# A change to a kernel

A Trainium2 kernel in Tile for eight cores. Each change is traced through the code before it is run; then its result is given, and at the end why.

## The kernel

This version passes the check below. Parts that the changes do not touch are left out, as marked.

~~~python
import concourse.bass as bass
import concourse.tile as tile
from concourse import mybir
from concourse.masks import make_identity
BF = mybir.dt.bfloat16
F32 = mybir.dt.float32
AF = mybir.ActivationFunctionType
ALU = mybir.AluOpType
AX = mybir.AxisListType
ET = mybir.EngineType
CORES = ("core_a", "core_b", "hbm")
EPS = 1e-5
N = 16
HALF = 256
NSPLIT = 3
REP = 48
NDA = 6
SET_EXP = "natural_log_exp_and_others"
def input_shard_spec():
    return {
        "x": (CORES, None, None),
        "cond_2048": (CORES, None),
        "mask_BxSx1_fk1": (CORES, None, None),
    }
def kernel(tc: tile.TileContext, ins: dict, outs: list) -> None:
    nc = tc.nc
    engines = {ET.Activation, ET.PE, ET.DVE, ET.Pool, ET.SP}
    with (
        tc.sbuf_pool(name="keep", bufs=1) as keep,
        tc.tile_pool(name="dr", bufs=1, space=bass.MemoryType.DRAM) as dr,
        tc.psum_pool(name="ps0", bufs=1) as ps0,
    ):
        with tc.sbuf_pool(name="early", bufs=1) as early, tc.psum_pool(name="ps", bufs=8) as ps:
            with tc.manual_schedule(engines=engines):
                env = front(tc, nc, ins, keep, early, ps, ps0, dr)
        with (
            tc.sbuf_pool(name="late", bufs=1, reuse_waits="tile") as late,
            tc.psum_pool(name="ps2", bufs=1, reuse_waits="tile") as ps2,
        ):
            with tc.manual_schedule(engines=engines):
                back(tc, nc, outs[0], keep, late, ps2, ps0, dr, env)
class Env:
    pass
def front(tc, nc, ins, keep, early, ps, ps0, dr):
    V, S, G, PE, SY = nc.vector, nc.scalar, nc.gpsimd, nc.tensor, nc.sync
    def mm_tile(shape, dt=F32, name="mm"):
        return ps.tile(shape, dt, name=name, tag="mm", bufs=7)
    x_sb = early.tile([128, 4, 512], BF, name="x_sb")
    x_ap = ins["x"].rearrange("b (i p) d -> p (b i) d", p=128)
    for i in range(4):
        (SY if i % 2 == 0 else S).dma_start(out=x_sb[:, i, :], in_=x_ap[:, i, :])
    rows_a = early.tile([16, 128], BF, name="rows_a")
    def vec_rows(eng, dst, nm):
        eng.dma_start(out=dst, in_=ins[nm].rearrange("(r f) -> r f", f=128))
    def row(nm, name, eng, lo=0, hi=512):
        t = early.tile([1, hi - lo], BF, name=name)
        eng.dma_start(out=t[:], in_=ins[nm][lo:hi].rearrange("(o f) -> o f", o=1))
        return t
    def load_w(nm, eng, kt, f):
        t = early.tile([128, kt, f], BF, name="w_" + nm)
        eng.dma_start(out=t[:], in_=ins[nm].rearrange("(k p) f -> p k f", p=128))
        return t
    vec_rows(SY, rows_a[0:4, :], "L0_cond_ln_w")
    vec_rows(S, rows_a[4:8, :], "L0_cond_ln_b")
    S.preload_act_table_set(SET_EXP)
    SY.dma_start(out=rows_a[8:16, :], in_=ins["cond_2048"].rearrange("b (r f) -> (b r) f", f=128))
    wk = load_w("L0_cond_Wk", SY, 4, 512)
    kv_rows = early.tile([2, 512], BF, name="kv_rows")
    kb_rows = early.tile([2, 512], BF, name="kb_rows")
    warm = early.tile([128, 512], BF, name="warm")
# ... lines 71 to 73 left out
    mrow = early.tile([1, 512], BF, name="mrow")
    mcol_bf = early.tile([128, 4], BF, name="mcol_bf")
    G.dma_start(out=mrow[:], in_=ins["mask_BxSx1_fk1"].rearrange("b t o -> (b o) t"))
    G.dma_start(out=kb_rows[1:2, :], in_=ins["L0_cond_bk"].rearrange("(o f) -> o f", o=1))
    G.dma_start(out=mcol_bf[:], in_=ins["mask_BxSx1_fk1"].rearrange("b (i p) o -> p (b i o)", p=128))
    wv = load_w("L0_cond_Wv", SY, 4, 512)
    bvB = early.tile([128, 512], BF, name="bvB")
    SY.dma_start(out=bvB[:], in_=ins["L0_cond_bv"][0:512].partition_broadcast(128))
    wq = load_w("L0_cond_Wq", SY, 4, 512)
    convw = early.tile([128, 8, 4], BF, name="convw")
    SY.dma_start(out=convw[:], in_=ins["L1_cond_conv_w"].rearrange("(e p) j -> p e j", p=128))
# ... lines 85 to 88 left out
    rows_b = early.tile([nb, 128], BF, name="rows_b")
# ... lines 90 to 93 left out
    for nm, _ in row_specs:
        vec_rows(SY, rows_b[off_b[nm][0]:off_b[nm][1], :], nm)
    wemb = load_w("L0_cond_W_emb", SY, 8, 1024)
    boB = early.tile([128, 512], BF, name="boB")
    SY.dma_start(out=boB[:], in_=ins["L0_cond_b_out"][0:512].partition_broadcast(128))
    wout0 = load_w("L0_cond_W_out", SY, 4, 512)
    alog = early.tile([128, 8, N], BF, name="alog")
    SY.dma_start(out=alog[:], in_=ins["L1_cond_A_log"].rearrange("(e p) n -> p e n", p=128))
    dtw_n = early.tile([128, 8, 64], BF, name="dtw_n")
    SY.dma_start(out=dtw_n[:], in_=ins["L1_cond_dt_proj_w"].rearrange("(e p) r -> p e r", p=128))
    dtwT = keep.tile([97, 1024], BF, name="dtwT")
    V.memset(dtwT[64:96, :], 0.0)
    SY.dma_start(out=dtwT[96:97, :], in_=ins["L1_cond_dt_proj_b"].rearrange("(o f) -> o f", o=1))
    gate_row = early.tile([1, 512], BF, name="gate_row")
    SY.dma_start(out=gate_row[:], in_=ins["L1_cond_ada_b"][1024:1536].rearrange("(o f) -> o f", o=1))
    adaT = early.tile([128, 8, 1024], BF, name="adaT")
    adaG = early.tile([128, 8, 512], BF, name="adaG")
    SY.dma_start_transpose(out=adaT[:], in_=ins["L1_cond_ada_w"][0:1024, :])
    SY.dma_start_transpose(out=adaG[:], in_=ins["L1_cond_ada_w"][1024:1536, :])
    winT = keep.tile([128, 4, 2048], BF, name="winT")
    SY.dma_start_transpose(out=winT[:, :, 0:1024], in_=ins["L1_cond_in_proj_w"][0:1024, :])
    xpT = keep.tile([128, 8, 96], BF, name="xpT")
    SY.dma_start_transpose(out=xpT[:], in_=ins["L1_cond_x_proj_w"][:, :])
    SY.dma_start_transpose(out=winT[:, :, 1024:2048], in_=ins["L1_cond_in_proj_w"][1024:2048, :])
    ident = keep.tile([128, 128], BF, name="ident")
    make_identity(nc, ident[:])
    nhalf = keep.tile([128, 4], F32, name="nhalf")
    V.memset(nhalf[:], -0.5)
    eps_c = keep.tile([128, 1], F32, name="eps_c")
    V.memset(eps_c[:], EPS)
    ones_row = early.tile([1, 128], BF, name="ones_row")
    V.memset(ones_row[:], 1.0)
    ind2 = early.tile([128, 2], BF, name="ind2")
# ... lines 127 to 129 left out
    att_bd = early.tile([128, 4, 128], BF, name="att_bd")
    G.memset(att_bd[:], 0.0)
    mcol = early.tile([128, 4], F32, name="mcol")
    G.tensor_copy(out=mcol[:], in_=mcol_bf[:])
    G.tensor_scalar(out=kv_rows[0:1, :], in0=mrow[:], scalar1=-1.0, scalar2=1.0e6, op0=ALU.add, op1=ALU.mult)
    xin = keep.tile([128, 8, 515], BF, name="xin")
    G.memset(xin[:, :, 0:3], 0.0)
    xd = keep.tile([97, 512], BF, name="xd")
    G.memset(xd[96:97, :], 1.0)
    pw = ps0.tile([128, 512], F32, name="pw", tag="acc", bufs=1)
    def fill(n):
        for _ in range(n):
            PE.matmul(pw[:], lhsT=warm[:, 0:128], rhs=warm[:], start=True, stop=True)
    fill(10)
    def stats(src, name):
        st = early.tile([128, 6], F32, name=name + "_st", tag="st", bufs=4)
        V.bn_stats(out=st[:], in_=src)
        mv = early.tile([128, 2], F32, name=name + "_mv", tag="mv", bufs=8)
        V.bn_aggr(out=mv[:], in_=st[:])
        return mv
    def stats_many(srcs, name):
        sts = [early.tile([128, 6], F32, name=f"{name}_st", tag="st", bufs=4) for _ in srcs]
        for st, src in zip(sts, srcs):
            V.bn_stats(out=st[:], in_=src)
        mvs = [early.tile([128, 2], F32, name=f"{name}_mv", tag="mv", bufs=8) for _ in srcs]
        for st, mv in zip(sts, mvs):
            V.bn_aggr(out=mv[:], in_=st[:])
        return mvs
    def rstd_act(mv, name):
        r = early.tile([128, 1], F32, name=name + "_r", tag="rstd", bufs=8)
        S.activation(out=r[:], in_=mv[:, 1:2], func=AF.Ln, bias=eps_c[:])
        S.activation(out=r[:], in_=r[:], func=AF.Exp, scale=-0.5)
        return r
    def rstd_pool(mv, name):
        r = early.tile([128, 1], F32, name=name + "_r", tag="rstd", bufs=8)
        V.tensor_scalar_add(out=mv[:, 1:2], in0=mv[:, 1:2], scalar1=EPS)
        G.tensor_tensor(out=r[:], in0=mv[:, 1:2], in1=nhalf[:, 0:1], op=ALU.pow)
        return r
    def hat(dst, src, mv, r):
        V.tensor_scalar(out=dst, in0=src, scalar1=mv[:, 0:1], scalar2=r[:], op0=ALU.subtract, op1=ALU.mult)
    def hat_act(dst, src, mv, r, eng=G):
        nmr = early.tile([128, 1], F32, name="nmr", tag="nmr", bufs=2)
        eng.tensor_scalar(out=nmr[:], in0=mv[:, 0:1], scalar1=r[:], scalar2=-1.0, op0=ALU.mult, op1=ALU.mult)
        S.activation(out=dst, in_=src, func=AF.Identity, scale=r[:], bias=nmr[:])
    xhat = early.tile([128, 4, 512], BF, name="xhat", tag="t2")
    xnT = early.tile([128, 4, 512], BF, name="xnT")
    pend = []
    for i in range(4):
        mv = stats(x_sb[:, i, :], f"ln1_{i}")
        pend.append((mv, rstd_act(mv, f"ln1_{i}")))
        if i == 1:
            hat(xhat[:, 0, :], x_sb[:, 0, :], *pend[0])
        if i >= 2:
            hat_act(xhat[:, i - 1, :], x_sb[:, i - 1, :], *pend[i - 1], V)
    hat(xhat[:, 3, :], x_sb[:, 3, :], *pend[3])
    pa = mm_tile([128, 16], BF, name="pa")
    PE.transpose(out=pa[:], in_=rows_a[:], identity=ident[0:16, 0:16])
    cols_a = keep.tile([128, 16], F32, name="cols_a")
    S.copy(out=cols_a[:], in_=pa[:])
    pts = [mm_tile([128, 512], BF, name="pt") for k in range(4)]
    for i in range(4):
        for k in range(4):
            PE.transpose(out=pts[k][:, i * 128:(i + 1) * 128], in_=xhat[:, i, k * 128:(k + 1) * 128], identity=ident[:])
        fill(3 if i < 3 else 4)
    for k in range(4):
        if k % 2 == 0:
            S.activation(out=xnT[:, k, :], in_=pts[k][:], func=AF.Identity, scale=cols_a[:, k:k + 1], bias=cols_a[:, 4 + k:5 + k])
        else:
            V.tensor_scalar(out=xnT[:, k, :], in0=pts[k][:], scalar1=cols_a[:, k:k + 1], scalar2=cols_a[:, 4 + k:5 + k],
                            op0=ALU.mult, op1=ALU.add)
    cnd = cols_a[:, 8:16]
    sg = keep.tile([128, 8], F32, name="sg")
    S.activation(out=sg[:], in_=cnd, func=AF.Exp, scale=-1.0)
    V.tensor_scalar_add(out=sg[:], in0=sg[:], scalar1=1.0)
    V.reciprocal(out=sg[:], in_=sg[:])
    sc_bf = keep.tile([128, 8], BF, name="sc_bf")
    V.tensor_tensor(out=sc_bf[:], in0=cnd, in1=sg[:], op=ALU.mult)
    dw = keep.tile([128, 8, 4, 128], BF, name="dw")
    dD = keep.tile([128, 8, 128], BF, name="dD")
    def conv_diag(e):
        G.tensor_tensor(out=dw[:, e], in0=ident[:].unsqueeze(1).to_broadcast([128, 4, 128]),
                        in1=convw[:, e, :].unsqueeze(2).to_broadcast([128, 4, 128]), op=ALU.mult)
    ek = early.tile([128, 4, 512], BF, name="ek", tag="t1")
    ksum = keep.tile([128, 4], F32, name="ksum")
    for j in range(4):
        pk = mm_tile([128, 512], name="pk")
        for k in range(4):
            PE.matmul(pk[:], lhsT=wk[:, k, j * 128:(j + 1) * 128], rhs=xnT[:, k, :], start=(k == 0), stop=False)
        PE.matmul(pk[:], lhsT=kb_rows[:, j * 128:(j + 1) * 128], rhs=kv_rows[:], start=False, stop=True)
        nm = early.tile([128, 1], F32, name="nm", tag="nm", bufs=4)
        V.tensor_reduce(out=nm[:], in_=pk[:], axis=AX.X, op=ALU.max, negate=True)
        S.activation(out=ek[:, j, :], in_=pk[:], func=AF.Exp, bias=nm[:], accum_out=ksum[:, j:j + 1])
    sc_rep = early.tile([128, 8, 128], BF, name="sc_rep")
    v_sb = early.tile([128, 4, 512], BF, name="v_sb", tag="t4")
    def values(i):
        pv = mm_tile([128, 512], name="pv")
        for k in range(4):
            PE.matmul(pv[:], lhsT=xnT[:, k, i * 128:(i + 1) * 128], rhs=wv[:, k, :], start=(k == 0), stop=(k == 3))
        V.tensor_tensor(out=v_sb[:, i, :], in0=pv[:], in1=bvB[:], op=ALU.add)
    ekT = early.tile([128, 4, 512], BF, name="ekT")
    def keys_t(i):
        pt = mm_tile([128, 512], BF, name="pt")
        for j in range(4):
            PE.transpose(out=pt[:, j * 128:(j + 1) * 128], in_=ek[:, j, i * 128:(i + 1) * 128], identity=ident[:])
        S.activation(out=ekT[:, i, :], in_=pt[:], func=AF.Copy, scale=mcol[:, i:i + 1])
    eq = early.tile([128, 4, 512], BF, name="eq")
    eqT = early.tile([128, 4, 512], BF, name="eqT")
    def queries(i):
        pq = mm_tile([128, 512], name="pq")
        for k in range(4):
            PE.matmul(pq[:], lhsT=xnT[:, k, i * 128:(i + 1) * 128], rhs=wq[:, k, :], start=(k == 0), stop=False)
        PE.matmul(pq[:], lhsT=ones_row[:], rhs=bq_row[:], start=False, stop=True)
        return pq
    def query_exp(i, pq):
        qm = early.tile([128, 8], F32, name="qm", tag="qm", bufs=2)
        pq3 = pq[:].rearrange("p (h d) -> p h d", d=64)
        V.tensor_reduce(out=qm[:], in_=pq3, axis=AX.X, op=ALU.max)
        qs = early.tile([128, 8, 64], F32, name="qs", tag="f32tmp", bufs=4)
        V.tensor_tensor(out=qs[:], in0=pq3, in1=qm[:].unsqueeze(2).to_broadcast([128, 8, 64]), op=ALU.subtract)
        S.activation(out=eq[:, i, :], in_=qs[:].rearrange("p h d -> p (h d)"), func=AF.Exp)
    rqs = {}
    def query_sums(hf):
        p = mm_tile([128, 2, 8], name="pqs")
        for q in range(2):
            i = 2 * hf + q
            for j in range(4):
                PE.matmul(p[:, q, 2 * j:2 * j + 2], lhsT=eqT[:, j, i * 128:(i + 1) * 128], rhs=ind2[:], start=True, stop=True)
        rq = early.tile([128, 2, 8], F32, name="rq", tag="rq", bufs=2)
        V.reciprocal(out=rq[:], in_=p[:])
        rqs[hf] = rq
    def queries_t(i):
        pt = mm_tile([128, 512], BF, name="pt")
        for j in range(4):
            PE.transpose(out=pt[:, j * 128:(j + 1) * 128], in_=eq[:, i, j * 128:(j + 1) * 128], identity=ident[:])
        S.copy(out=eqT[:, :, i * 128:(i + 1) * 128], in_=pt[:].rearrange("p (j t) -> p j t", j=4))
    for e in range(6):
        conv_diag(e)
    G.tensor_copy(out=sc_rep[:], in_=sc_bf[:].unsqueeze(2).to_broadcast([128, 8, 128]))
    for e in range(6, 8):
        conv_diag(e)
    def colb(nm, a=0, b=None):
        lo, hi = off_b[nm]
        return cols_b[:, lo + a:(hi if b is None else lo + b)]
    def g_add1(ap):
        G.tensor_scalar(out=ap, in0=ap, scalar1=1.0, scalar2=1.0, op0=ALU.add, op1=ALU.mult)
    def cond_product(w, name):
        p = mm_tile([128, 8, REP], name=name)
        for m in range(8):
            for k in range(8):
                PE.matmul(p[:, m, :], lhsT=w[:, k, m * 128:(m + 1) * 128], rhs=sc_rep[:, k, 0:REP],
                          start=(k == 0), stop=(k == 7))
        return p[:, :, 0]
    yhat = early.tile([128, 4, 512], BF, name="yhat", tag="t2")
    yns = {}
    def attend(i):
        py = mm_tile([128, 512], name="py")
        for j in range(4):
            PE.matmul(py[:, j * 128:(j + 1) * 128], lhsT=eqT[:, j, i * 128:(i + 1) * 128], rhs=att_bd[:, j, :],
                      start=True, stop=True)
        y = early.tile([128, 512], BF, name="y", tag="y", bufs=2)
        V.tensor_tensor(out=y[:].rearrange("p (h d) -> p h d", d=64), in0=py[:].rearrange("p (h d) -> p h d", d=64),
                        in1=rqs[i // 2][:, i % 2, :].unsqueeze(2).to_broadcast([128, 8, 64]), op=ALU.mult)
        ys[i] = y
    ys = {}
    def ystats(*tiles):
        mvs = stats_many([ys[i][:] for i in tiles], f"ln2_{tiles[0]}")
        for i, mv in zip(tiles, mvs):
            yns[i] = (ys[i][:], mv, rstd_pool(mv, f"ln2_{i}"))
    s2 = keep.tile([128, 4], F32, name="s2")
    b2 = keep.tile([128, 4], F32, name="b2")
    x1 = keep.tile([128, 4, 512], F32, name="x1")
    x1h = early.tile([128, 4, 512], BF, name="x1h", tag="t1")
    hT = early.tile([128, 4, 512], BF, name="hT", tag="t4")
    xn3T = keep.tile([128, 4, 512], BF, name="xn3T")
    pos, x1s = {}, {}
    def resid_start(i):
        pos[i] = mm_tile([128, 512], name="po")
        PE.matmul(pos[i][:], lhsT=ident[:], rhs=xb[:, i, :], start=True, stop=False)
    def hidden(hf):
        pt = mm_tile([128, 4, HALF], BF, name="pt")
        for k in range(4):
            for q in range(2):
                i = 2 * hf + q
                PE.transpose(out=pt[:, k, q * 128:(q + 1) * 128], in_=yhat[:, i, k * 128:(k + 1) * 128], identity=ident[:])
        for k in range(4):
            S.activation(out=hT[:, k, hf * HALF:(hf + 1) * HALF], in_=pt[:, k, :], func=AF.Silu,
                         scale=s2[:, k:k + 1], bias=b2[:, k:k + 1])
    def resid(i, now=True):
        po = pos[i]
        for k in range(4):
            PE.matmul(po[:], lhsT=hT[:, k, i * 128:(i + 1) * 128], rhs=wout0[:, k, :], start=False, stop=(k == 3))
        if now:
            resid_stats(i)
    def resid_stats(i):
        po = pos[i]
        mv = stats(po[:], f"ln3_{i}")
        x1s[i] = (mv, rstd_pool(mv, f"ln3_{i}"))
    def x1hat(i, eng):
        mv, r = x1s[i]
        if eng is V:
            hat(x1h[:, i, :], pos[i][:], mv, r)
        else:
            hat_act(x1h[:, i, :], pos[i][:], mv, r)
    def keep_x1(i):
        S.copy(out=x1[:, i, :], in_=pos[i][:])
    s3 = keep.tile([128, 4], F32, name="s3")
    b3 = keep.tile([128, 4], F32, name="b3")
    def modulate(hf):
        pt = [mm_tile([128, 2, HALF], BF, name="pt") for _ in range(2)]
        for k in range(4):
            for q in range(2):
                i = 2 * hf + q
                PE.transpose(out=pt[k % 2][:, k // 2, q * 128:(q + 1) * 128], in_=x1h[:, i, k * 128:(k + 1) * 128], identity=ident[:])
        return pt
    def modulate_evac(hf, pt, both):
        tsl = slice(hf * HALF, (hf + 1) * HALF)
        for k in range(4):
            if both and k % 2 == 0:
                S.activation(out=xn3T[:, k, tsl], in_=pt[k % 2][:, k // 2, :], func=AF.Identity, scale=s3[:, k:k + 1], bias=b3[:, k:k + 1])
            else:
                V.tensor_scalar(out=xn3T[:, k, tsl], in0=pt[k % 2][:, k // 2, :], scalar1=s3[:, k:k + 1], scalar2=b3[:, k:k + 1],
                                op0=ALU.mult, op1=ALU.add)
    gate = keep.tile([128, 512], BF, name="gate")
    def make_gate():
        pg = ps0.tile([128, 512], F32, name="pg", tag="acc", bufs=1)
        for k in range(8):
            PE.matmul(pg[:], lhsT=sc_rep[:, k, :], rhs=adaG[:, k, :], start=(k == 0), stop=False)
        PE.matmul(pg[:], lhsT=ones_row[:], rhs=gate_row[:], start=False, stop=True)
        return lambda: S.copy(out=gate[:], in_=pg[:])
    u = keep.tile([128, 8, 512], BF, name="u")
    sz = keep.tile([128, 8, 512], BF, name="sz")
    B_t = keep.tile([128, 4, N], BF, name="B_t")
    def in_proj(alloc, e2, hf, eng):
        t0 = hf * HALF
        pi = alloc([128, 2, HALF], name="pi")
        for q in range(2):
            e = 2 * e2 + q
            for k in range(4):
                PE.matmul(pi[:, q, :], lhsT=winT[:, k, e * 128:(e + 1) * 128], rhs=xn3T[:, k, t0:t0 + HALF],
                          start=(k == 0), stop=(k == 3))
        dst = xin[:, 2 * e2:2 * e2 + 2, 3 + t0:3 + t0 + HALF]
        if eng is V:
            return [("V", lambda: V.tensor_copy(out=dst, in_=pi[:]))]
        return [("S", lambda: S.copy(out=dst, in_=pi[:]))]
    def conv(alloc, e2, hf, func):
        t0 = hf * HALF
        pc = alloc([128, 2, HALF], name="pc")
        for q in range(2):
            e = 2 * e2 + q
            for j in range(4):
                PE.matmul(pc[:, q, :], lhsT=dw[:, e, j, :], rhs=xin[:, e, t0 + j:t0 + j + HALF],
                          start=(j == 0), stop=(j == 3))
        return [("S", lambda e=2 * e2 + q, q=q: S.activation(
            out=u[:, e, t0:t0 + HALF], in_=pc[:, q, :], func=func, bias=colb("L1_cond_conv_b", e, e + 1))) for q in range(2)]
    def z_proj(alloc, e2, hf, func):
        t0 = hf * HALF
        pz = alloc([128, 2, HALF], name="pz")
        for q in range(2):
            e = 2 * e2 + q
            for k in range(4):
                PE.matmul(pz[:, q, :], lhsT=winT[:, k, 1024 + e * 128:1024 + (e + 1) * 128], rhs=xn3T[:, k, t0:t0 + HALF],
                          start=(k == 0), stop=(k == 3))
        return [("S", lambda: S.activation(out=sz[:, 2 * e2:2 * e2 + 2, t0:t0 + HALF], in_=pz[:], func=func))]
    def x_proj(alloc, hf):
        t0 = hf * HALF
        px = alloc([96, HALF], name="px")
        for e in range(8):
            PE.matmul(px[:], lhsT=xpT[:, e, :], rhs=u[:, e, t0:t0 + HALF], start=(e == 0), stop=(e == 7))
        return [("V", lambda: V.tensor_copy(out=xd[0:96, t0:t0 + HALF], in_=px[:]))]
    def b_cols(alloc, hf):
        pB = alloc([128, 2, 32], BF, name="pB")
        for q in range(2):
            tb = 2 * hf + q
            PE.transpose(out=pB[:, q, :], in_=xd[64:96, tb * 128:(tb + 1) * 128], identity=ident[64:96, 64:96])
        return [("V", lambda: V.tensor_copy(out=B_t[:, 2 * hf:2 * hf + 2, :], in_=pB[:, :, 0:16]))]
    def run(fs):
        for _, f in fs:
            f()
    xb = early.tile([128, 4, 512], BF, name="xb")
    for i in range(4):
        G.tensor_tensor(out=xb[:, i, :], in0=x_sb[:, i, :], in1=boB[:], op=ALU.add)
# ... lines 411 to 420 left out
    rk = keep.tile([128, 4], F32, name="rk")
    V.reciprocal(out=rk[:], in_=ksum[:])
# ... lines 423 to 429 left out
    PE.transpose(out=pb[:], in_=rows_b[:], identity=ident[0:nb, 0:nb])
    cols_b = keep.tile([128, nb], F32, name="cols_b")
    S.copy(out=cols_b[:], in_=pb[:])
    pq2 = queries(2)
    for lo in (0, 64):
        V.tensor_tensor(out=att_bd[lo:lo + 64, :, lo:lo + 64], in0=patt[lo:lo + 64, :, lo:lo + 64],
                        in1=rk[lo:lo + 64, :].unsqueeze(2).to_broadcast([64, 4, 64]), op=ALU.mult)
    Aneg = keep.tile([128, 8, N], F32, name="Aneg")
    S.activation(out=Aneg[:], in_=alog[:], func=AF.Exp)
# ... lines 439 to 443 left out
    emb = keep.tile([128, 8], F32, name="emb")
    V.tensor_tensor(out=emb[:], in0=pe_, in1=colb("L0_cond_b_emb"), op=ALU.add)
    g_add1(emb[:, 0:4])
    G.tensor_tensor(out=s2[:], in0=emb[:, 0:4], in1=colb("L0_cond_ln2_w"), op=ALU.mult)
    G.tensor_tensor(out=b2[:], in0=emb[:, 0:4], in1=colb("L0_cond_ln2_b"), op=ALU.mult)
    G.tensor_tensor(out=b2[:], in0=b2[:], in1=emb[:, 4:8], op=ALU.add)
# ... lines 450 to 454 left out
    G.tensor_scalar(out=Aneg[:], in0=Aneg[:], scalar1=-1.0, scalar2=1.0, op0=ALU.mult, op1=ALU.mult)
    G.tensor_tensor(out=dD[:], in0=ident[:].unsqueeze(1).to_broadcast([128, 8, 128]),
                    in1=colb("L1_cond_D_param").unsqueeze(2).to_broadcast([128, 8, 128]), op=ALU.mult)
# ... lines 458 to 469 left out
        PE.transpose(out=pdw[:, e * 128:(e + 1) * 128], in_=dtw_n[:, e, :], identity=ident[:])
    x1hat(0, V)
    ada = keep.tile([128, 8], F32, name="ada")
    V.tensor_tensor(out=ada[:], in0=pad, in1=colb("L1_cond_ada_b", 0, 8), op=ALU.add)
    g_add1(ada[:, 4:8])
    G.tensor_tensor(out=s3[:], in0=ada[:, 4:8], in1=colb("L1_cond_ln_g"), op=ALU.mult)
    G.tensor_tensor(out=b3[:], in0=ada[:, 4:8], in1=colb("L1_cond_ln_b"), op=ALU.mult)
    G.tensor_tensor(out=b3[:], in0=b3[:], in1=ada[:, 0:4], op=ALU.add)
# ... lines 478 to 489 left out
    S.copy(out=dtwT[0:64, :], in_=pdw[:])
# ... lines 491 to 511 left out
    dt_sb = keep.tile([128, 8, 512], F32, name="dt_sb")
    def dt_proj(alloc, e2, hf):
        t0 = hf * HALF
        pd = alloc([128, 2, HALF], name="pd")
        for q in range(2):
            e = 2 * e2 + q
            PE.matmul(pd[:, q, :], lhsT=dtwT[:, e * 128:(e + 1) * 128], rhs=xd[:, t0:t0 + HALF], start=True, stop=True)
        return [("S", lambda: S.activation(out=dt_sb[:, 2 * e2:2 * e2 + 2, t0:t0 + HALF], in_=pd[:], func=AF.Softplus))]
    env = Env()
    env.__dict__.update({k: v for k, v in locals().items() if k != "env"})
    env.cscr = [dr.tile([N, HALF], BF, name=f"cscr{hf}") for hf in range(2)]
    SY.dma_start(out=env.cscr[0][:], in_=xd[80:96, 0:HALF])
    run(b_cols(mm_tile, 0))
    S.preload_act_table_set("softplus")
    for e2 in range(4):
        run(dt_proj(mm_tile, e2, 0))
    S.preload_act_table_set(SET_EXP)
    env.gate_evac = make_gate()
    return env
def back(tc, nc, out, keep, late, ps, ps0, dr, env):
    V, S, G, PE, SY = nc.vector, nc.scalar, nc.gpsimd, nc.tensor, nc.sync
    ident, xd, B_t, Aneg, dt_sb, u, sz, dD, gate, x1 = (
        getattr(env, k) for k in ("ident", "xd", "B_t", "Aneg", "dt_sb", "u", "sz", "dD", "gate", "x1"))
    def mm_tile(shape, dt=F32, name="mm"):
        return ps.tile(shape, dt, name=name, tag="mm", bufs=2)
    def acc_tile(shape, dt=F32, name="acc"):
        return ps0.tile(shape, dt, name=name, tag="acc", bufs=1)
    turn = [0]
    def any_tile(shape, dt=F32, name="any"):
        turn[0] += 1
        return (acc_tile if turn[0] % 2 else mm_tile)(shape, dt, name=name)
    dB = late.tile([128, 4, N, 128], BF, name="dB")
    Cb = late.tile([128, N, 512], BF, name="Cb")
    dA_bufs = [late.tile([128, 1024], F32, name=f"dA{r}") for r in range(NDA)]
    yz = late.tile([128, 8, 512], BF, name="yz")
    hl = late.tile([128, 8, N], BF, name="hl")
    cw = late.tile([128, 8, N], BF, name="cw")
    ex0 = late.tile([128, 8, N], F32, name="ex0")
    mine = late.tile([128, 4, 512], BF, name="mine")
    every = [late.tile([128, 8, 512], BF, name=f"every{g}")[:] for g in range(2)]
    every.insert(0, env.winT[:].rearrange("p k f -> p (k f)").rearrange("p (r f) -> p r f", r=8))
    E0 = 8 - NSPLIT
    woT = late.tile([128, 8, 512], BF, name="woT")
    def clear_first(b):
        G.memset(b[:].rearrange("p (n t) -> p n t", t=HALF)[:, :, 0:1], 0.0)
    def load_c(hf):
        t0 = hf * HALF
        for h in range(2):
            SY.dma_start(out=Cb[:, 8 * h:8 * h + 8, t0:t0 + HALF], in_=env.cscr[hf][8 * h:8 * h + 8, :].partition_broadcast(128))
    def diag_b(eng, tb, g):
        eng.tensor_tensor(out=dB[:, tb, 4 * g:4 * g + 4, :], in0=ident[:].unsqueeze(1).to_broadcast([128, 4, 128]),
                          in1=B_t[:, tb, 4 * g:4 * g + 4].unsqueeze(2).to_broadcast([128, 4, 128]), op=ALU.mult)
    dtuT = {}
    dtus = {}
    def make_dtu(eng, gi):
        e, t0, tl = groups[gi]
        dtu = late.tile([128, HALF], BF, name="dtu", tag="dtu", bufs=4)
        eng.tensor_tensor(out=dtu[:, 0:tl], in0=dt_sb[:, e, t0:t0 + tl], in1=u[:, e, t0:t0 + tl], op=ALU.mult)
        dtus[gi] = dtu
    def prep(gi, eng):
        e, t0, tl = groups[gi]
        dtu = dtus.pop(gi)
        ptu = mm_tile([128, HALF], BF, name="ptu")
        for q in range(tl // 128):
            PE.transpose(out=ptu[:, q * 128:(q + 1) * 128], in_=dtu[:, q * 128:(q + 1) * 128], identity=ident[:])
        t = late.tile([128, 2, 128], BF, name="dtuT", tag="dtuT", bufs=4)
        dst, src = t[:, 0:tl // 128, :], ptu[:, 0:tl].rearrange("p (a b) -> p a b", b=128)
        if eng is V:
            V.tensor_copy(out=dst, in_=src)
        else:
            S.copy(out=dst, in_=src)
        dtuT[e, t0] = t
    def carry(lo, hi):
        G.tensor_tensor(out=cw[:, lo:hi, :], in0=ex0[:, lo:hi, :], in1=hl[:, lo:hi, :], op=ALU.mult)
    def start_decay(t0):
        V.tensor_tensor(out=ex0[:], in0=Aneg[:], in1=dt_sb[:, :, t0:t0 + 1].to_broadcast([128, 8, N]), op=ALU.mult)
        S.activation(out=ex0[:], in_=ex0[:], func=AF.Exp)
    groups = [(e, 0, HALF) for e in range(8)]
    groups += [(e, HALF, HALF if e < E0 else 128) for e in range(8)]
    groups += [(e, HALF + 128, 128) for e in range(E0, 8)]
    pieces, first_piece, last_piece = [], {}, {}
    for gi, (e, t0, tl) in enumerate(groups):
        nn = 1024 // tl
        first_piece[gi] = len(pieces)
        for n0 in range(0, N, nn):
            pieces.append((gi, e, t0, tl, n0, nn))
        last_piece[gi] = len(pieces) - 1
    K = len(pieces)
    k_b = first_piece[8]
    first_small = first_piece[8 + E0]
    pbbs, hcs, pys, hs = {}, {}, {}, {}
    def prep_at(gi):
        return first_piece[gi] - 6
    def exps(k):
        gi, e, t0, tl, n0, nn = pieces[k]
        da = dA_bufs[k % NDA][:].rearrange("p (n t) -> p n t", t=tl)
        if first_small <= k < first_small + NDA:
            G.memset(da[:, :, 0:1], 0.0)
        for q in range(nn):
            S.activation(out=da[:, q, 1:tl], in_=dt_sb[:, e, t0 + 1:t0 + tl], func=AF.Exp, scale=Aneg[:, e, n0 + q:n0 + q + 1])
    def bmm(k):
        gi, e, t0, tl, n0, nn = pieces[k]
        pbb = ps.tile([128, 1024], F32, name="pbb", tag="big", bufs=2)
        pbbs[k] = pbb
        pb3 = pbb[:].rearrange("p (n t) -> p n t", t=tl)
        carry = t0 > 0
        nq = nn // 2
        tb0 = t0 // 128
        for g in range(2):
            ns = slice(g * nq, (g + 1) * nq)
            for b in reversed(range(tl // 128)):
                PE.matmul(pb3[:, ns, b * 128:(b + 1) * 128], lhsT=dtuT[e, t0][:, b, :],
                          rhs=dB[:, tb0 + b, n0 + g * nq:n0 + (g + 1) * nq, :], start=True, stop=not (carry and b == 0))
            if carry:
                PE.matmul(pb3[:, ns, 0], lhsT=ident[:], rhs=cw[:, e, n0 + g * nq:n0 + (g + 1) * nq], start=False, stop=True)
    def scan(k):
        gi, e, t0, tl, n0, nn = pieces[k]
        h = late.tile([128, 1024], BF, name="h", tag="h", bufs=6)
        V.tensor_tensor_scan(out=h[:], data0=dA_bufs[k % NDA][:], data1=pbbs.pop(k)[:], initial=0.0, op0=ALU.mult, op1=ALU.add)
        h3 = h[:].rearrange("p (n t) -> p n t", t=tl)
        hc = late.tile([128, 1024], BF, name="hc", tag="hc", bufs=4)
        hcs[k] = hc[:].rearrange("p (n t) -> p n t", t=tl)
        (V if k == K - 1 else G).tensor_tensor(out=hcs[k], in0=h3, in1=Cb[:, n0:n0 + nn, t0:t0 + tl], op=ALU.mult)
        hs[k] = h3
    def save_state(k):
        gi, e, t0, tl, n0, nn = pieces[k]
        h3 = hs.pop(k)
        if t0 + tl < 512:
            S.copy(out=hl[:, e, n0:n0 + nn], in_=h3[:, :, tl - 1])
    def ysum(k):
        gi, e, t0, tl, n0, nn = pieces[k]
        if k == first_piece[gi]:
            pys[gi] = ps.tile([128, HALF], F32, name="py", tag="py", bufs=1)
            PE.matmul(pys[gi][:, 0:tl], lhsT=dD[:, e, :], rhs=u[:, e, t0:t0 + tl], start=True, stop=False)
        py = pys[gi][:, 0:tl]
        hc = hcs.pop(k)
        for q in range(nn):
            PE.matmul(py, lhsT=ident[:], rhs=hc[:, q, :], start=False, stop=(k == last_piece[gi] and q == nn - 1))
    def gated(gi):
        e, t0, tl = groups[gi]
        V.tensor_tensor(out=yz[:, e, t0:t0 + tl], in0=pys[gi][:, 0:tl], in1=sz[:, e, t0:t0 + tl], op=ALU.mult)
    accs = {}
    def project(i, es, alloc=acc_tile):
        if i not in accs:
            accs[i] = alloc([128, 512], name="po2")
        for e in es:
            PE.matmul(accs[i][:], lhsT=yz[:, e, i * 128:(i + 1) * 128], rhs=woT[:, e, :], start=(e == 0), stop=(e == 7))
    def finish(i):
        V.tensor_tensor(out=mine[:, i, :], in0=accs.pop(i)[:], in1=x1[:, i, :], op=ALU.add)
    def gather(g, lo, nt):
        with tc.collective(replica_groups=[list(range(8))], shared_outs=[every[g]], sems=1) as cc:
            (recv,) = cc.sems
            cc.remote_dma_broadcast_einops(every[g], mine[:, lo:lo + nt, :].rearrange("p i d -> p (i d)"),
                                           remote_sem=recv, repeat="R p f -> S p R f")
            cc.wait_inc(recv, 16, acquire=[every[g]])
        for r in range(8):
            SY.dma_start(out=out[r, lo * 128:(lo + nt) * 128, :].rearrange("(i p) d -> p i d", p=128),
                         in_=every[g][:, r, :].rearrange("p (i d) -> p i d", d=512))
    def act_silu(parts, first=True, last=None):
        def f():
            if first:
                S.preload_act_table_set("silu_and_others")
            for ap in parts:
                S.activation(out=ap, in_=ap, func=AF.Silu)
            if last:
                S.preload_act_table_set(last)
        return f
    def dt_a():
        return [("S", lambda: S.preload_act_table_set("softplus"))] + [x for e2 in range(3) for x in env.dt_proj(acc_tile if e2 == 2 else mm_tile, e2, 1)]
    def dt_b():
        return [("A", f) for _, f in env.dt_proj(mm_tile, 3, 1)] + [("A", lambda: S.preload_act_table_set(SET_EXP))]
    def x_rest():
        SY.dma_start(out=env.cscr[1][:], in_=xd[80:96, HALF:512])
        load_c(1)
        return env.b_cols(mm_tile, 1)
    pe_work, act_work = {}, {}
    seq = [lambda: env.in_proj(any_tile, 0, 1, V), lambda: env.in_proj(any_tile, 1, 1, V),
           lambda: env.in_proj(any_tile, 2, 1, V), lambda: env.conv(any_tile, 0, 1, AF.Identity),
           lambda: env.in_proj(any_tile, 3, 1, V), lambda: env.conv(any_tile, 1, 1, AF.Identity),
           lambda: env.conv(any_tile, 2, 1, AF.Identity), lambda: env.conv(any_tile, 3, 1, AF.Identity),
           lambda: env.z_proj(any_tile, 1, 0, AF.Copy),
           lambda: env.z_proj(any_tile, 2, 0, AF.Copy), lambda: env.z_proj(any_tile, 3, 0, AF.Copy)]
    for i, f in enumerate(seq):
        pe_work[i] = f
    KS = len(seq) + 1
    act_work[KS] = [act_silu([sz[:, 2:8, 0:HALF], u[:, :, HALF:512]], last=SET_EXP)]
    pe_work[KS + 3] = lambda: env.x_proj(mm_tile, 1)
    pe_work[KS + 6] = dt_a
    pe_work[KS + 7] = lambda: dt_b() + x_rest()
    for i in range(4):
        pe_work[KS + 9 + i] = lambda i=i: env.z_proj(any_tile, i, 1, AF.Copy)
    act_work[k_b] = [act_silu([sz[:, :, HALF:512]], last=SET_EXP)]
    dve_work, pool_work = {}, {}
    for g in range(4):
        for q in range(2):
            (pool_work if q else dve_work).setdefault(KS + 10 + 2 * g, []).append(
                lambda g=g, q=q: diag_b(G if q else V, 2 + q, g))
    dve_work.setdefault(KS + 17, []).append(lambda: V.tensor_tensor(
        out=woT[:], in0=woT[:], in1=gate[:].unsqueeze(1).to_broadcast([128, 8, 512]), op=ALU.mult))
    act_work.setdefault(KS + 10, []).append(lambda: start_decay(HALF))
    pool_work.setdefault(k_b - 4, []).append(lambda: carry(0, 6))
    pool_work.setdefault(k_b + 6, []).append(lambda: carry(6, 8))
    act_work.setdefault(last_piece[15] - 3, []).append(lambda: start_decay(HALF + 128))
    for e in range(E0, 8):
        pool_work.setdefault(last_piece[e + 8] + 2, []).append(lambda e=e: carry(e, e + 1))
    due = {last_piece[gi] + 2: gi for gi in range(len(groups))}
    after = {}
    def at(k, *fs):
        after.setdefault(k, []).extend(fs)
    last = last_piece
    for i in range(2):
        at(last[7] + 3 + 3 * i, lambda i=i: project(i, range(0, 4)))
        at(last[7] + 4 + 3 * i, lambda i=i: project(i, range(4, 8)))
        at(last[7] + 5 + 3 * i, lambda i=i: finish(i))
    at(last[7] + 9, lambda: gather(0, 0, 2))
    at(last[12] + 3, lambda: project(2, range(0, E0)))
    for e in range(E0, 8):
        at(last[8 + e] + 2, lambda e=e: project(2, [e]))
    at(last[15] + 3, lambda: finish(2), lambda: gather(1, 2, 1))
    at(last[15] + 2, lambda: project(3, range(0, E0), mm_tile))
    for j, e in enumerate(range(E0, 7)):
        at(last[16 + j] + 2, lambda e=e: project(3, [e]))
    load_c(0)
    SY.dma_start_transpose(out=woT[:], in_=env.ins["L1_cond_out_proj_w"][:, :])
    for b in dA_bufs[0:3]:
        clear_first(b)
# ... lines 738 to 741 left out
        clear_first(b)
    for tb in range(2):
        diag_b(V, tb, 0)
    make_dtu(V, 0)
    prep(0, V)
    AH = NDA - 1
    for k in range(AH):
        exps(k)
        if k == 0:
            env.gate_evac()
    bmm(0)
    evac_act, evac = [], []
    for k in range(K + 3):
        for gi in range(1, len(groups)):
            if max(0, first_piece[gi] - 10) == k and gi:
                make_dtu(G, gi)
            if prep_at(gi) == k:
                prep(gi, S)
        if k + 1 < K:
            bmm(k + 1)
        if k == 1:
            prep(1, S)
        if 0 <= k - 2 < K:
            ysum(k - 2)
        if k + AH < K:
# ... lines 767 to 769 left out
        for f in evac_act:
            f()
        old, evac = evac, (pe_work[k]() if k in pe_work else [])
        evac_act = [f for eng, f in evac if eng == "S"]
        for eng, f in evac:
            if eng == "A":
                f()
        for f in act_work.get(k, []) + pool_work.get(k, []):
            f()
        if k < K:
            scan(k)
        for eng, f in old:
            if eng == "V":
                f()
        for f in dve_work.get(k, []):
            f()
        if k in due:
            gated(due[k])
        for f in after.get(k, []):
            f()
    project(3, [7])
    finish(3)
    gather(2, 3, 1)
~~~

## The check

Each version is built for the chip and then run in the instruction-level simulator with its race detector on. The run must end, and the outputs must be finite and agree with the reference within bounds. A version can fail by a data race, a semaphore race, a deadlock, NaN or inf, wrong values, a read of memory that it has not written, or a refusal by the build. The simulator fills memory that was never written with NaN and refuses most reads of bytes that still belong to an earlier tile. Tile gives a tile its slot at its first write; tiles of one tag take their slots in the order in which the code first writes them, while other ready work may be reordered; a deadlock over slots is found when the kernel is built.

## Change 1, to the kernel above

~~~diff
--- before.py
+++ after.py
@@ -12,6 +12,7 @@
 EPS = 1e-5
 N = 16
 HALF = 256
+TAIL = 448
 NSPLIT = 3
 REP = 48
 NDA = 6
@@ -140,7 +141,7 @@
     def fill(n):
         for _ in range(n):
             PE.matmul(pw[:], lhsT=warm[:, 0:128], rhs=warm[:], start=True, stop=True)
-    fill(10)
+    fill(11)
     def stats(src, name):
         st = early.tile([128, 6], F32, name=name + "_st", tag="st", bufs=4)
         V.bn_stats(out=st[:], in_=src)
@@ -174,14 +175,20 @@
     xhat = early.tile([128, 4, 512], BF, name="xhat", tag="t2")
     xnT = early.tile([128, 4, 512], BF, name="xnT")
     pend = []
+    for h in range(2):
+        mv = early.tile([128, 2, 2], F32, name="ln1_mv", tag="mv1", bufs=2)
+        sts = [early.tile([128, 6], F32, name="ln1_st", tag="st", bufs=4) for _ in range(2)]
+        for q in range(2):
+            V.bn_stats(out=sts[q][:], in_=x_sb[:, 2 * h + q, :])
+        for q in range(2):
+            V.bn_aggr(out=mv[:, q, :], in_=sts[q][:])
+        r = early.tile([128, 2], F32, name="ln1_r", tag="rstd1", bufs=2)
+        S.activation(out=r[:], in_=mv[:, :, 1], func=AF.Ln, bias=eps_c[:])
+        S.activation(out=r[:], in_=r[:], func=AF.Exp, scale=-0.5)
+        for q in range(2):
+            pend.append((mv[:, q, :], r[:, q:q + 1]))
     for i in range(4):
-        mv = stats(x_sb[:, i, :], f"ln1_{i}")
-        pend.append((mv, rstd_act(mv, f"ln1_{i}")))
-        if i == 1:
-            hat(xhat[:, 0, :], x_sb[:, 0, :], *pend[0])
-        if i >= 2:
-            hat_act(xhat[:, i - 1, :], x_sb[:, i - 1, :], *pend[i - 1], V)
-    hat(xhat[:, 3, :], x_sb[:, 3, :], *pend[3])
+        hat(xhat[:, i, :], x_sb[:, i, :], *pend[i])
     pa = mm_tile([128, 16], BF, name="pa")
     PE.transpose(out=pa[:], in_=rows_a[:], identity=ident[0:16, 0:16])
     cols_a = keep.tile([128, 16], F32, name="cols_a")
@@ -190,7 +197,8 @@
     for i in range(4):
         for k in range(4):
             PE.transpose(out=pts[k][:, i * 128:(i + 1) * 128], in_=xhat[:, i, k * 128:(k + 1) * 128], identity=ident[:])
-        fill(3 if i < 3 else 4)
+        if i == 3:
+            fill(3)
     for k in range(4):
         if k % 2 == 0:
             S.activation(out=xnT[:, k, :], in_=pts[k][:], func=AF.Identity, scale=cols_a[:, k:k + 1], bias=cols_a[:, 4 + k:5 + k])
@@ -546,10 +554,10 @@
     yz = late.tile([128, 8, 512], BF, name="yz")
     hl = late.tile([128, 8, N], BF, name="hl")
     cw = late.tile([128, 8, N], BF, name="cw")
-    ex0 = late.tile([128, 8, N], F32, name="ex0")
+    ex = {t0: late.tile([128, 8, N], F32, name=f"ex{t0}") for t0 in (HALF, HALF + 128, TAIL)}
     mine = late.tile([128, 4, 512], BF, name="mine")
-    every = [late.tile([128, 8, 512], BF, name=f"every{g}")[:] for g in range(2)]
-    every.insert(0, env.winT[:].rearrange("p k f -> p (k f)").rearrange("p (r f) -> p r f", r=8))
+    freed = env.winT[:].rearrange("p k f -> p (k f)")
+    every = [freed, freed[:, 0:4096], freed[:, 4096:8192], late.tile([128, 4096], BF, name="every")[:]]
     E0 = 8 - NSPLIT
     woT = late.tile([128, 8, 512], BF, name="woT")
     def clear_first(b):
@@ -565,11 +573,13 @@
     dtus = {}
     def make_dtu(eng, gi):
         e, t0, tl = groups[gi]
+        tl = max(tl, 128)
         dtu = late.tile([128, HALF], BF, name="dtu", tag="dtu", bufs=4)
         eng.tensor_tensor(out=dtu[:, 0:tl], in0=dt_sb[:, e, t0:t0 + tl], in1=u[:, e, t0:t0 + tl], op=ALU.mult)
         dtus[gi] = dtu
     def prep(gi, eng):
         e, t0, tl = groups[gi]
+        tl = max(tl, 128)
         dtu = dtus.pop(gi)
         ptu = mm_tile([128, HALF], BF, name="ptu")
         for q in range(tl // 128):
@@ -581,14 +591,19 @@
         else:
             S.copy(out=dst, in_=src)
         dtuT[e, t0] = t
-    def carry(lo, hi):
-        G.tensor_tensor(out=cw[:, lo:hi, :], in0=ex0[:, lo:hi, :], in1=hl[:, lo:hi, :], op=ALU.mult)
+        if t0 == HALF + 128:
+            dtuT[e, TAIL] = t
+    def carry(t0, lo, hi):
+        G.tensor_tensor(out=cw[:, lo:hi, :], in0=ex[t0][:, lo:hi, :], in1=hl[:, lo:hi, :], op=ALU.mult)
     def start_decay(t0):
-        V.tensor_tensor(out=ex0[:], in0=Aneg[:], in1=dt_sb[:, :, t0:t0 + 1].to_broadcast([128, 8, N]), op=ALU.mult)
-        S.activation(out=ex0[:], in_=ex0[:], func=AF.Exp)
+        lo = 0 if t0 == HALF else E0
+        x = ex[t0][:, lo:8, :]
+        V.tensor_tensor(out=x, in0=Aneg[:, lo:8, :], in1=dt_sb[:, lo:8, t0:t0 + 1].to_broadcast([128, 8 - lo, N]), op=ALU.mult)
+        S.activation(out=x, in_=x, func=AF.Exp)
     groups = [(e, 0, HALF) for e in range(8)]
     groups += [(e, HALF, HALF if e < E0 else 128) for e in range(8)]
-    groups += [(e, HALF + 128, 128) for e in range(E0, 8)]
+    groups += [(e, HALF + 128, 64) for e in range(E0, 8)]
+    groups += [(e, TAIL, 64) for e in range(E0, 8)]
     pieces, first_piece, last_piece = [], {}, {}
     for gi, (e, t0, tl) in enumerate(groups):
         nn = 1024 // tl
@@ -598,14 +613,14 @@
         last_piece[gi] = len(pieces) - 1
     K = len(pieces)
     k_b = first_piece[8]
-    first_small = first_piece[8 + E0]
+    first_small = (first_piece[8 + E0], first_piece[16])
     pbbs, hcs, pys, hs = {}, {}, {}, {}
     def prep_at(gi):
         return first_piece[gi] - 6
     def exps(k):
         gi, e, t0, tl, n0, nn = pieces[k]
         da = dA_bufs[k % NDA][:].rearrange("p (n t) -> p n t", t=tl)
-        if first_small <= k < first_small + NDA:
+        if any(f <= k < f + NDA for f in first_small):
             G.memset(da[:, :, 0:1], 0.0)
         for q in range(nn):
             S.activation(out=da[:, q, 1:tl], in_=dt_sb[:, e, t0 + 1:t0 + tl], func=AF.Exp, scale=Aneg[:, e, n0 + q:n0 + q + 1])
@@ -619,9 +634,10 @@
         tb0 = t0 // 128
         for g in range(2):
             ns = slice(g * nq, (g + 1) * nq)
-            for b in reversed(range(tl // 128)):
-                PE.matmul(pb3[:, ns, b * 128:(b + 1) * 128], lhsT=dtuT[e, t0][:, b, :],
-                          rhs=dB[:, tb0 + b, n0 + g * nq:n0 + (g + 1) * nq, :], start=True, stop=not (carry and b == 0))
+            for b in reversed(range(max(tl // 128, 1))):
+                w, c0 = min(tl, 128), t0 % 128
+                PE.matmul(pb3[:, ns, b * 128:b * 128 + w], lhsT=dtuT[e, t0][:, b, :],
+                          rhs=dB[:, tb0 + b, n0 + g * nq:n0 + (g + 1) * nq, c0:c0 + w], start=True, stop=not (carry and b == 0))
             if carry:
                 PE.matmul(pb3[:, ns, 0], lhsT=ident[:], rhs=cw[:, e, n0 + g * nq:n0 + (g + 1) * nq], start=False, stop=True)
     def scan(k):
@@ -631,17 +647,26 @@
         h3 = h[:].rearrange("p (n t) -> p n t", t=tl)
         hc = late.tile([128, 1024], BF, name="hc", tag="hc", bufs=4)
         hcs[k] = hc[:].rearrange("p (n t) -> p n t", t=tl)
-        (V if k == K - 1 else G).tensor_tensor(out=hcs[k], in0=h3, in1=Cb[:, n0:n0 + nn, t0:t0 + tl], op=ALU.mult)
         hs[k] = h3
+        if t0 == HALF + 128:
+            V.tensor_tensor(out=cw[:, e, n0:n0 + nn], in0=ex[TAIL][:, e, n0:n0 + nn], in1=h3[:, :, tl - 1], op=ALU.mult)
+        if k < K - 1:
+            times_c(k, G)
+    def times_c(k, eng):
+        gi, e, t0, tl, n0, nn = pieces[k]
+        eng.tensor_tensor(out=hcs[k], in0=hs[k], in1=Cb[:, n0:n0 + nn, t0:t0 + tl], op=ALU.mult)
     def save_state(k):
         gi, e, t0, tl, n0, nn = pieces[k]
         h3 = hs.pop(k)
-        if t0 + tl < 512:
+        if t0 + tl < 512 and tl > 64:
             S.copy(out=hl[:, e, n0:n0 + nn], in_=h3[:, :, tl - 1])
     def ysum(k):
         gi, e, t0, tl, n0, nn = pieces[k]
         if k == first_piece[gi]:
-            pys[gi] = ps.tile([128, HALF], F32, name="py", tag="py", bufs=1)
+            if gi == len(groups) - 1:
+                pys[gi] = ps.tile([128, 1024], F32, name="py_last", tag="big", bufs=2)
+            else:
+                pys[gi] = ps.tile([128, HALF], F32, name="py", tag="py", bufs=1)
             PE.matmul(pys[gi][:, 0:tl], lhsT=dD[:, e, :], rhs=u[:, e, t0:t0 + tl], start=True, stop=False)
         py = pys[gi][:, 0:tl]
         hc = hcs.pop(k)
@@ -651,22 +676,27 @@
         e, t0, tl = groups[gi]
         V.tensor_tensor(out=yz[:, e, t0:t0 + tl], in0=pys[gi][:, 0:tl], in1=sz[:, e, t0:t0 + tl], op=ALU.mult)
     accs = {}
+    spans = {0: (0, 128), 1: (128, 256), 2: (256, 384), "b": (384, TAIL), "c": (384, 512)}
     def project(i, es, alloc=acc_tile):
         if i not in accs:
             accs[i] = alloc([128, 512], name="po2")
+        lo, hi = spans[i]
         for e in es:
-            PE.matmul(accs[i][:], lhsT=yz[:, e, i * 128:(i + 1) * 128], rhs=woT[:, e, :], start=(e == 0), stop=(e == 7))
+            PE.matmul(accs[i][0:hi - lo, :], lhsT=yz[:, e, lo:hi], rhs=woT[:, e, :], start=(e == 0), stop=(e == 7))
     def finish(i):
-        V.tensor_tensor(out=mine[:, i, :], in0=accs.pop(i)[:], in1=x1[:, i, :], op=ALU.add)
-    def gather(g, lo, nt):
-        with tc.collective(replica_groups=[list(range(8))], shared_outs=[every[g]], sems=1) as cc:
+        ti, rows = (i, slice(0, 128)) if i in (0, 1, 2) else (3, slice(0, 64) if i == "b" else slice(64, 128))
+        V.tensor_tensor(out=mine[rows, ti, :], in0=accs.pop(i)[rows, :], in1=x1[rows, ti, :], op=ALU.add)
+    def gather(g, rows, lo, nt):
+        w, p0, p1 = nt * 512, rows.start, rows.stop
+        dst = every[g].rearrange("p (r f) -> p r f", r=8)[rows]
+        with tc.collective(replica_groups=[list(range(8))], shared_outs=[dst], sems=1) as cc:
             (recv,) = cc.sems
-            cc.remote_dma_broadcast_einops(every[g], mine[:, lo:lo + nt, :].rearrange("p i d -> p (i d)"),
+            cc.remote_dma_broadcast_einops(dst, mine[rows, lo:lo + nt, :].rearrange("p i d -> p (i d)"),
                                            remote_sem=recv, repeat="R p f -> S p R f")
-            cc.wait_inc(recv, 16, acquire=[every[g]])
+            cc.wait_inc(recv, 16, acquire=[dst])
         for r in range(8):
-            SY.dma_start(out=out[r, lo * 128:(lo + nt) * 128, :].rearrange("(i p) d -> p i d", p=128),
-                         in_=every[g][:, r, :].rearrange("p (i d) -> p i d", d=512))
+            o = out[r, lo * 128:(lo + nt) * 128, :] if nt > 1 else out[r, lo * 128 + p0:lo * 128 + p1, :]
+            SY.dma_start(out=o.rearrange("(i p) d -> p i d", p=p1 - p0), in_=dst[:, r, :].rearrange("p (i d) -> p i d", d=512))
     def act_silu(parts, first=True, last=None):
         def f():
             if first:
@@ -679,7 +709,9 @@
     def dt_a():
         return [("S", lambda: S.preload_act_table_set("softplus"))] + [x for e2 in range(3) for x in env.dt_proj(acc_tile if e2 == 2 else mm_tile, e2, 1)]
     def dt_b():
-        return [("A", f) for _, f in env.dt_proj(mm_tile, 3, 1)] + [("A", lambda: S.preload_act_table_set(SET_EXP))]
+        for _, f in env.dt_proj(mm_tile, 3, 1):
+            f()
+        S.preload_act_table_set(SET_EXP)
     def x_rest():
         SY.dma_start(out=env.cscr[1][:], in_=xd[80:96, HALF:512])
         load_c(1)
@@ -693,11 +725,13 @@
            lambda: env.z_proj(any_tile, 2, 0, AF.Copy), lambda: env.z_proj(any_tile, 3, 0, AF.Copy)]
     for i, f in enumerate(seq):
         pe_work[i] = f
-    KS = len(seq) + 1
+    KS = len(seq)
+    pre_work = {}
     act_work[KS] = [act_silu([sz[:, 2:8, 0:HALF], u[:, :, HALF:512]], last=SET_EXP)]
     pe_work[KS + 3] = lambda: env.x_proj(mm_tile, 1)
     pe_work[KS + 6] = dt_a
-    pe_work[KS + 7] = lambda: dt_b() + x_rest()
+    pe_work[KS + 5] = x_rest
+    pre_work[KS + 8] = [dt_b]
     for i in range(4):
         pe_work[KS + 9 + i] = lambda i=i: env.z_proj(any_tile, i, 1, AF.Copy)
     act_work[k_b] = [act_silu([sz[:, :, HALF:512]], last=SET_EXP)]
@@ -709,11 +743,12 @@
     dve_work.setdefault(KS + 17, []).append(lambda: V.tensor_tensor(
         out=woT[:], in0=woT[:], in1=gate[:].unsqueeze(1).to_broadcast([128, 8, 512]), op=ALU.mult))
     act_work.setdefault(KS + 10, []).append(lambda: start_decay(HALF))
-    pool_work.setdefault(k_b - 4, []).append(lambda: carry(0, 6))
-    pool_work.setdefault(k_b + 6, []).append(lambda: carry(6, 8))
+    pool_work.setdefault(k_b - 4, []).append(lambda: carry(HALF, 0, 6))
+    pool_work.setdefault(k_b + 6, []).append(lambda: carry(HALF, 6, 8))
     act_work.setdefault(last_piece[15] - 3, []).append(lambda: start_decay(HALF + 128))
+    act_work.setdefault(last_piece[15] - 2, []).append(lambda: start_decay(TAIL))
     for e in range(E0, 8):
-        pool_work.setdefault(last_piece[e + 8] + 2, []).append(lambda e=e: carry(e, e + 1))
+        pool_work.setdefault(last_piece[e + 8] + 2, []).append(lambda e=e: carry(HALF + 128, e, e + 1))
     due = {last_piece[gi] + 2: gi for gi in range(len(groups))}
     after = {}
     def at(k, *fs):
@@ -723,14 +758,18 @@
         at(last[7] + 3 + 3 * i, lambda i=i: project(i, range(0, 4)))
         at(last[7] + 4 + 3 * i, lambda i=i: project(i, range(4, 8)))
         at(last[7] + 5 + 3 * i, lambda i=i: finish(i))
-    at(last[7] + 9, lambda: gather(0, 0, 2))
+    full = slice(0, 128)
+    at(last[7] + 9, lambda: gather(0, full, 0, 2))
     at(last[12] + 3, lambda: project(2, range(0, E0)))
     for e in range(E0, 8):
         at(last[8 + e] + 2, lambda e=e: project(2, [e]))
-    at(last[15] + 3, lambda: finish(2), lambda: gather(1, 2, 1))
-    at(last[15] + 2, lambda: project(3, range(0, E0), mm_tile))
-    for j, e in enumerate(range(E0, 7)):
-        at(last[16 + j] + 2, lambda e=e: project(3, [e]))
+    at(last[15] + 3, lambda: finish(2), lambda: gather(1, full, 2, 1))
+    at(last[15] + 2, lambda: project("b", range(0, E0), mm_tile))
+    for j, e in enumerate(range(E0, 8)):
+        at(last[16 + j] + 2, lambda e=e: project("b", [e]))
+    at(last[18] + 1, lambda: project("c", range(0, E0)))
+    at(K - 1, lambda: times_c(K - 1, V), lambda: project("c", [E0]))
+    at(K, lambda: finish("b"), lambda: gather(2, slice(0, 64), 3, 1), lambda: project("c", [E0 + 1]))
     load_c(0)
     SY.dma_start_transpose(out=woT[:], in_=env.ins["L1_cond_out_proj_w"][:, :])
     for b in dA_bufs[0:3]:
@@ -742,8 +781,9 @@
         clear_first(b)
     for tb in range(2):
         diag_b(V, tb, 0)
-    make_dtu(V, 0)
-    prep(0, V)
+    for gi in range(3):
+        make_dtu(V, gi)
+        prep(gi, V)
     AH = NDA - 1
     for k in range(AH):
         exps(k)
@@ -752,15 +792,17 @@
     bmm(0)
     evac_act, evac = [], []
     for k in range(K + 3):
-        for gi in range(1, len(groups)):
-            if max(0, first_piece[gi] - 10) == k and gi:
+        for gi in range(3, len(groups)):
+            if groups[gi][1] == TAIL:
+                continue
+            if max(0, first_piece[gi] - 10) == k:
                 make_dtu(G, gi)
             if prep_at(gi) == k:
                 prep(gi, S)
         if k + 1 < K:
             bmm(k + 1)
-        if k == 1:
-            prep(1, S)
+        for f in pre_work.get(k, []):
+            f()
         if 0 <= k - 2 < K:
             ysum(k - 2)
         if k + AH < K:
@@ -787,6 +829,6 @@
             gated(due[k])
         for f in after.get(k, []):
             f()
-    project(3, [7])
-    finish(3)
-    gather(2, 3, 1)
+    project("c", [7])
+    finish("c")
+    gather(3, slice(64, 128), 3, 1)
~~~

### Trace

1. The diff, in order:
- `TAIL = 448` is added; `fill(10)` becomes `fill(11)`.
- ln1 statistics are paired: `mv` [128,2,2] (tag mv1), `r` [128,2] (tag rstd1); all four hats go on V; the fills between the transposes shrink.
- `ex0` becomes three `ex` tiles; `every` is two halves of `winT`, the whole of it, and one late tile.
- `make_dtu`/`prep` use width at least 128; `dtuT[e, TAIL]` aliases the 384 tile.
- `carry` takes `t0` and `start_decay` uses `ex[t0]`; the groups of 128 tokens at 384 become 64 + 64; `first_small` becomes a pair.
- `bmm` handles tl = 64; `scan` writes `cw` for the tail; `times_c` is split off; `save_state` skips tl = 64.
- The last `py` takes tag `big`; `project`/`finish`/`gather` work on spans "b" and "c".
- `dt_b` runs at once, through `pre_work`; `KS` falls from 12 to 11; `x_rest` moves to KS+5, `dt_b` to KS+8.
- The preps of groups 0 to 2 move ahead of the loop, on V; `prep(1, S)` at k == 1 goes.

2. Piece table. Groups 0–7: 4 pieces each, 0–31. Groups 8–12: 32–51. Groups 13, 14, 15 (tl 128): 52–53, 54–55, 56–57. Groups 16–18 (tl 64, nn 16): 58, 59, 60. Groups 19–21: 61, 62, 63. K = 64, as before.

3. ln1. `mv[:, q, :]` is written by `bn_aggr` for both q before `S.activation(out=r[:], in_=mv[:, :, 1] ...)`. Tag st has 4 buffers for 4 tiles; mv1 and rstd1 have 2 for 2. `pend[i]` gives `mv[:, 0:1]` and indexes `r` as a [128,1] view with `r[:]`. Every byte has a writer, and the in-order V and S work forms no ring here.

4. bmm at tl = 64. nq = 8, so 8·64 = 512 fp32 fill one bank. For 448: tb0 = 3, c0 = 64, `dB[..., 64:128]` against the whole 128-token `dtuT` tile gives tokens 448–511. The carry lands on column 0 with its bits set by the preceding matmul. The shapes agree. `exps` zeroes column 0 for pieces 58–63, one per each of six buffers.

5. PSUM banks: mm 2, big 2·2, py 1, acc 1, which is 8. `py_last` [128,1024] is the same size as `pbb`; at k = 65 its slot is that of piece 62, read by `scan(62)` at 62. Closed by that scan.

6. `gather`: `every[1]` lies in `every[0]`. The local reads of `every[0]` are by SY DMAs earlier in the code, and `shared_outs=[dst]` declares the buffer. The ready handshake sits inside the collective, whose text is not printed; nothing printed contradicts it.

7. Does dt work reach S under the right table? `pe_work[KS + 6]` = 17 runs `dt_a`; its entries are all "S", so they run at iteration 18 in `for f in evac_act`. `pre_work[KS + 8]` = 19 runs `dt_b`, then restores SET_EXP before that iteration's exps. The order holds. `x_proj` is at 14, evacuated on V at 15; `x_rest` at 16 reads `xd` after that.

8. Moving `dt_a` from 18 to 17 changes its neighbours on tag mm. Which mm tiles live between 17 and the evacuation at 18? `env.dt_proj(acc_tile if e2 == 2 else mm_tile, e2, 1)`: e2 = 0 and 1 take mm, e2 = 2 takes acc. `mm_tile` has `bufs=2`. So pd0 and pd1 hold both mm slots until the Softplus activations on S at iteration 18. (pB of 16 is evacuated on V at 17, after `scan(17)`, whose `bmm(17)` came earlier; that wait resolves.)

9. What allocates mm at iteration 18 ahead of `evac_act`? The top of the loop: `if prep_at(gi) == k: prep(gi, S)`. `prep_at(6)` = 24 − 6 = 18. So `prep(6, S)` comes first: `PE.transpose(out=ptu...)` into a third mm tile, then `S.copy(out=dst, in_=src)`. In code order S therefore has copy(ptu6), later the softplus preload, Softplus(pd0), Softplus(pd1).

10. The ring. copy(ptu6) on S waits for the transpose on PE. The transpose waits for the slot of pd0 or pd1. Those are freed only by Softplus(pd0) or Softplus(pd1), which stand behind copy(ptu6) on S. `tc.manual_schedule(engines=engines)` includes `ET.Activation` and `ET.PE`, so the written order stands on both; ScalarE's queue is strict FIFO per the Trainium skill (TensorE: Matmul & The Clock Gate). Could the acc slot serve? No: `prep` calls `mm_tile` only.

11. Comparison with the earlier numbers: KS was 12, `dt_a` was at 18 in `pe_work`, after `prep(6, S)` at the top of 18; the evacuation ran at 19, where no prep falls (the next is at 22). There ptu6 was first written before pd0, so its copy preceded the softplus work without any ring. The left-out lines 767 to 769 come after the prep in the iteration and cannot free pd0 ahead of copy(ptu6).

12. Other preps: k = 6, 10 and 14 meet at most one outstanding mm tile, since `any_tile` alternates acc and mm; at 22 z_proj of 21 holds at most one. `prep(18, S)` at 54 reuses group 14's dtuT slot, read by `bmm(55)` later in the same iteration; S waits on PE, but `bmm(55)` needs no S work behind that copy, so it resolves.

13. `cw` for e = 7: `carry(HALF + 128, 7, 8)` is at last_piece[15] + 2 = 59, in `pool_work`, while `bmm(60)` is issued at the top of iteration 59. Group 18 used to start at 62. So `bmm(60)` precedes the carry in code order and reads the seed from token 256: a wrong state for channels 896–1023 from token 384 on. That is a values fault, were the kernel to run.

14. Ranking. The slot ring at iteration 18 holds for every timing and is met when the slots are assigned, ahead of any value comparison. The stale carry would come second. The forecast is a deadlock over the mm slots.

Verdict before the run: it deadlocks (chance of passing: 4 in 100).

### Result

The version deadlocked.

~~~text
concourse.bass_interp.DeadlockException: Deadlock detected!
Tile ptu_1572 (needed by I-1573, InstMatmult from kernel.py::586) is waiting for a slot of tag 'mm' of pool 'ps2' (bufs=2); all of that tag's slots are held by pd_1557, pd_1560.
If the tiles on a line above must be live at the same time, raise bufs= for their tag or give some of them another tag.
Core 0, ins I-1574, InstMatmult from kernel.py::586 deadlocked waiting for instruction I-1573, InstMatmult from kernel.py::586 to start in instruction I-1574
Core 0, ins I-1576, InstTensorCopy from kernel.py::592 deadlocked waiting for instruction I-1574, InstMatmult from kernel.py::586 to complete in instruction I-1576
Core 0, ins I-1576, InstTensorCopy from kernel.py::592 deadlocked waiting for instruction I-1573, InstMatmult from kernel.py::586 to complete in instruction I-1576
Core 0, ins I-1580, InstMatmult from kernel.py::639 deadlocked waiting for instruction I-1574, InstMatmult from kernel.py::586 to start in instruction I-1580
Core 0, ins I-1581, InstMatmult from kernel.py::639 deadlocked waiting for instruction I-1580, InstMatmult from kernel.py::639 to start in instruction I-1581
Core 0, ins I-1582, InstMatmult from kernel.py::639 deadlocked waiting for instruction I-1581, InstMatmult from kernel.py::639 to start in instruction I-1582
Core 0, ins I-1583, InstMatmult from kernel.py::639 deadlocked waiting for instruction I-1580, InstMatmult from /opt
~~~

## Trying a fix

Steps 8 to 10 hold: ptu_1572 is group 6's `ptu`; pd_1557 and pd_1560 are `dt_a`'s mm tiles; I-1573, I-1574 transpose and I-1576 copies. The cut message adds nothing needed. `dt_a` must follow that prep, `dt_b` one iteration later. Step 13's late seed is mended in `scan`.

~~~diff
--- before.py
+++ after.py
@@ -649,6 +649,6 @@
         hcs[k] = hc[:].rearrange("p (n t) -> p n t", t=tl)
         hs[k] = h3
-        if t0 == HALF + 128:
-            V.tensor_tensor(out=cw[:, e, n0:n0 + nn], in0=ex[TAIL][:, e, n0:n0 + nn], in1=h3[:, :, tl - 1], op=ALU.mult)
+        if t0 + tl in (HALF + 128, TAIL):
+            V.tensor_tensor(out=cw[:, e, n0:n0 + nn], in0=ex[t0 + tl][:, e, n0:n0 + nn], in1=h3[:, :, tl - 1], op=ALU.mult)
         if k < K - 1:
             times_c(k, G)
@@ -659,5 +659,5 @@
         gi, e, t0, tl, n0, nn = pieces[k]
         h3 = hs.pop(k)
-        if t0 + tl < 512 and tl > 64:
+        if t0 == 0:
             S.copy(out=hl[:, e, n0:n0 + nn], in_=h3[:, :, tl - 1])
     def ysum(k):
@@ -730,7 +730,7 @@
     act_work[KS] = [act_silu([sz[:, 2:8, 0:HALF], u[:, :, HALF:512]], last=SET_EXP)]
     pe_work[KS + 3] = lambda: env.x_proj(mm_tile, 1)
-    pe_work[KS + 6] = dt_a
+    pe_work[KS + 7] = dt_a
     pe_work[KS + 5] = x_rest
-    pre_work[KS + 8] = [dt_b]
+    pre_work[KS + 9] = [dt_b]
     for i in range(4):
         pe_work[KS + 9 + i] = lambda i=i: env.z_proj(any_tile, i, 1, AF.Copy)
@@ -746,8 +746,6 @@
     pool_work.setdefault(k_b - 4, []).append(lambda: carry(HALF, 0, 6))
     pool_work.setdefault(k_b + 6, []).append(lambda: carry(HALF, 6, 8))
-    act_work.setdefault(last_piece[15] - 3, []).append(lambda: start_decay(HALF + 128))
+    act_work.setdefault(last_piece[12], []).append(lambda: start_decay(HALF + 128))
     act_work.setdefault(last_piece[15] - 2, []).append(lambda: start_decay(TAIL))
-    for e in range(E0, 8):
-        pool_work.setdefault(last_piece[e + 8] + 2, []).append(lambda e=e: carry(HALF + 128, e, e + 1))
     due = {last_piece[gi] + 2: gi for gi in range(len(groups))}
     after = {}
~~~

`dt_a` now allocates at 18 after `ptu`, its evacuation comes at 19, and `dt_b` at 20 restores SET_EXP before that iteration's exponentials; dt is complete before its reader at 21. Scans 56 and 57 write channel block 7's seed before `bmm(60)`, using decay prepared at 51. No tile is added. The remaining risk is the four gathers with reused `winT` halves, whose handshake is not printed. Chance of passing: 82 in 100.

The patched version passed the check.

The pass confirms that the slot cycle is gone; the patched version was not run on a chip. The patch cures it, and `dt_a` and `dt_b` each run one iteration later. It gives up the Pool `carry` at 384 for work on V. No run tested that hunk alone. "reused `winT` halves" fits two gathers: `every[0]` is all of `winT`, `every[3]` a late tile. The exponentials' place at iteration 20 is guessed from left-out lines.

## Why change 1 failed

The deciding rule is in the code: `tc.manual_schedule(engines=engines)` names Activation and PE, so each keeps its written order, and a slot must not be freed only by an instruction that stands behind one needing it. The starting kernel kept clear of this by running `dt_a` at 18, after `prep(6, S)`, and draining it at 19, where no prep falls. `dt_b` has to move too: left at 19, it would meet the same ring.

On a chip. The build stops while the instructions are being ordered, so no program exists and nothing reaches a chip.

The trace in hindsight. Steps 8 to 10 decided it, and they hold.

Step 13's order recounts correctly: `carry(HALF + 128, 7, 8)` at 59 comes after `bmm(60)` in the same iteration. The patched version writes that seed in `scan`, so its pass does not show whether the check would have rejected the late carry, or how large the error is.

Step 1, "The preps of groups 0 to 2 move ahead of the loop", is false for group 0: `prep(0, V)` already stood there; only 1 and 2 move.

Step 7's place of the exps rests on left-out lines. The patch leaves the code of steps 5 and 6 and the slot reuse of step 12 as they were, and the simulator found no fault in them.

To carry over. When a change shifts when a block of tiles is issued in a software-pipelined loop with a fixed engine order, list the tiles of that tag still undrained at each later allocation. Check that the instruction freeing a slot does not stand, on its engine, behind one that needs the new tile.
